# A change to a kernel

A Trainium2 kernel in raw Bass. Each change is traced through the code before it is run; then its result is given, and at the end why.

## The inputs

From the reference program:

~~~python
kernel_name = 'mk_vit_tower_cls_d1_tok_img256_3e24b0'
~~~

The reference program's inputs, by name, type and shape:

~~~text
x: float32 [32, 256, 64, 64]
cls_tok: float32 [1, 1, 256]
L0_tok_ln_q_w: float32 [256]
L0_tok_ln_q_b: float32 [256]
L0_tok_Wq: float32 [256, 256]
L0_tok_ln_kv_w: float32 [256]
L0_tok_ln_kv_b: float32 [256]
L0_tok_Wkv: float32 [512, 256]
L0_tok_proj_w: float32 [256, 256]
L0_tok_proj_b: float32 [256]
L0_attn_W_ih: float32 [256, 256]
L0_attn_W_hh: float32 [256, 256]
L0_attn_b_ih: float32 [256]
L0_attn_b_hh: float32 [256]
L0_ffn_router_w: float32 [8, 256]
L0_ffn_w1: float32 [8, 256, 256]
L0_ffn_b1: float32 [8, 256]
L0_ffn_w2: float32 [8, 256, 256]
L0_ffn_b2: float32 [8, 256]
~~~

## The kernel

This version passes the check below. Parts that the changes do not touch are left out, as marked.

~~~python
from contextlib import ExitStack
import concourse.bass as bass
from concourse import mybir
P = 128
F32 = mybir.dt.float32
F16 = mybir.dt.float16
ALU = mybir.AluOpType
ACT = mybir.ActivationFunctionType
X = mybir.AxisListType.X
B, C, IMG, STRIDE = 32, 256, 64, 4
HEADS, E = 8, 8
NPIX = STRIDE * STRIDE
D = C // HEADS
CC = C // P
TOKS = (IMG // STRIDE) ** 2
UNITS = B * TOKS // P
HALVES = TOKS // P
GP = P // NPIX
G = P // GP
PIX = P * NPIX
XBUF = 4
TS = 4
SUB = TS * NPIX
SUBS = PIX // SUB
XPARTS = 4
WSC = 64.0
EPS = 1e-5
XC = 3
T_ALL = UNITS + 1
SIZES = [30, 25, 10]
GROUPS = range(len(SIZES))
FIRST = [sum(SIZES[:g]) for g in GROUPS]
WIDE = 2 * P
TILES = [(2 * P * n + E * (WIDE - 1)) // WIDE for n in SIZES]
TILES_ALL = sum(TILES)
NT, NMAX = max(TILES), max(SIZES)
RX = 2
ROUND = 12582912.0
class Turn:
    width = 1
    def __init__(self, j, k):
        self.j, self.k = j, k
        self.two = k % 2
    def count(self, per, plus):
        return self.j * (self.width * per) + (self.k * per + plus)
class Unit(Turn):
    width = XBUF
    def __init__(self, j, k):
        super().__init__(j, k)
        self.x = k % XBUF
        self.c = k % XC
    def before(self, n=1):
        return Unit(self.j, self.k - n)
def wait(eng, sem, unit, per, plus):
    v = unit.count(per, plus)
    if isinstance(v, int) and v <= 0:
        return
    eng.wait_ge(sem, v)
def wait_all(eng, waits):
    values = [(sem, unit.count(per, plus)) for sem, unit, per, plus in waits]
    for _, v in values:
        eng.compute_val(v)
    for sem, v in values:
        if not isinstance(v, int) or v > 0:
            eng.wait_ge(sem, v)
def over_slots(eng, slot):
    for k in range(UNITS + 5):
        slot(eng, Unit(0, k), k < UNITS, 0 < k <= UNITS, 1 < k <= UNITS + 1, 2 < k <= UNITS + 2, k > 3)
def group_of(t):
    return [g for g in GROUPS if FIRST[g] <= t][-1]
def pieces_now(k):
    return [(g, k - FIRST[g] - SIZES[g] - 4) for g in GROUPS[:-1] if 0 <= k - FIRST[g] - SIZES[g] - 4 < 8]
def scatter_now(k):
    first = FIRST[0] + SIZES[0] + 4 + 8
    return [t for t in (2 * (k - first), 2 * (k - first) + 1) if 0 <= t < SIZES[0]]
def vit_tower(nc, xc_in, xp_in, cls_tok, ln_q_w, ln_q_b, wqT, ln_kv_w, ln_kv_w_col, ln_kv_b, wk, wvT, projT, proj_b,
              wihT, whhT, b_ih, b_hh, routerT, w1, b1, w2, b2, ident_in, spread_in, fold_in, pick_in, own_in, iota_in, tri_in, tile_in, before_in, out):
    base_dram = nc.dram_tensor("base_dram", [T_ALL, P, C], F32, kind="Internal").ap()
    rows_dram = nc.dram_tensor("rows_dram", [T_ALL, P, C], F32, kind="Internal").ap()
    xs_dram = [nc.dram_tensor(f"xs{g}_dram", [TILES[g] * WIDE, C], F32, kind="Internal").ap() for g in GROUPS]
    ys_dram = [nc.dram_tensor(f"ys{g}_dram", [TILES[g] * WIDE, C], F32, kind="Internal").ap() for g in GROUPS]
    ctx = ExitStack()
    with ctx:
        def sb(name, shape, dt=F32):
            return ctx.enter_context(nc.sbuf_tensor(name, shape, dt))
        def sem(name):
            return ctx.enter_context(nc.semaphore(name))
# ... lines 88 to 102 left out
        ones16 = sb("ones16", [P, P], F16)
        lg_all = sb("lg_all", [P, T_ALL, E])
        chain_s = sb("chain_s", [P, 7, NMAX * E])
        oh16 = sb("oh16", [P, NMAX, E], F16)
# ... lines 107 to 111 left out
        ec = sb("ec", [P, NT])
        gate = [sb(f"gate{i}", [P, T_ALL]) for i in range(2)]
        slot_u = [sb(f"slot{i}", [P, T_ALL], mybir.dt.uint32) for i in range(2)]
        etab = [sb(f"etab{g}", [P, TILES[g]], mybir.dt.int32) for g in GROUPS]
        kept16 = [x[:, :, :].rearrange("p g c -> p (g c)").bitcast(F16).rearrange("p (h e c n) -> p h e c n", h=2, e=E, c=CC)
                  for x in xp_kept]
        w1h, w1l, w2h, w2l = kept16[0][:, 0], kept16[0][:, 1], kept16[1][:, 0], kept16[1][:, 1]
        stage_a = ExitStack()
        def sa(name, shape, dt=F32):
            return stage_a.enter_context(nc.sbuf_tensor(name, shape, dt))
# ... lines 122 to 182 left out
        tokT = sa("tokT", [P, CC, P])
        xrow = [sa(f"xrow{i}", [P, C]) for i in range(RX)]
        pbank = [ctx.enter_context(nc.psum_tensor(f"bank{i}", [P, 512], F32)) for i in range(8)]
        FB, SB, AB, RB, BIG = pbank[0], pbank[1], pbank[2], pbank[3], pbank[4:8]
        names = """consts_in mem_set prep_pe prep_act prep_dve cls_pe cls_dve cls_pool w_ready
            rT_ps rT_done q_stat q_var q_ve_done q_rs_done rn_done rc_done rn_ps rnT_done q_ps qT_done u_ps u_done
            st_done px_ve_done px_done wide_done own_done rep_ps rep_done s_ps s_masked c_ps sc_done c_max c_sub ex_done
# ... lines 190 to 192 left out
            tri_done ones_set route le_done oh_done rk_ps rk_done slots_done tab etab_done w_hi w_lo""".split()
        s = {n: sem(n) for n in names}
        xc_sem = [sem(f"xc{i}_in") for i in range(XC)]
        base_out = [sem(f"base{i}_out") for i in range(2)]
        row_out = [sem(f"row{i}_out") for i in range(2)]
        clear = [sem(f"rows{g}_clear") for g in GROUPS]
        xrow_in = [sem(f"xrow{i}_in") for i in range(RX)]
        sent = [sem(f"xrow{i}_sent") for i in range(RX)]
        w1_in, w2_in = sem("w1_in"), sem("w2_in")
        xp_sem = [sem(f"xp{i}_in") for i in range(XBUF)]
        stage = xc[2][:, :, :].rearrange("p c (h n) -> p (c h) n", n=C)
        raw_q, raw_v, sv, wk32, raw_wk = [stage[:, n * CC:(n + 1) * CC, :] for n in range(5)]
# ... lines 205 to 215 left out
        NCONST = 25
        tokens = ExitStack()
        block = tokens.enter_context(nc.Block())
        def unit_number(eng, u, ahead=0):
            n = u.j * XBUF + (u.k + ahead)
            return n if isinstance(n, int) else eng.snap(n, min_val=0, max_val=UNITS - 1)
        def wait_xc(eng, u):
            eng.wait_ge(xc_sem[u.c], XPARTS * 16 * (u.k // XC + 1))
        def wait_xp(eng, u):
            eng.wait_ge(xp_sem[u.x], XPARTS * (u.j * 16 + (u.k // XBUF + 1) * 16))
        def load_xc(sp, i, n):
            for q in range(XPARTS):
                c, h = q // 2, q % 2 * (PIX // 2)
                sp.dma_start(xc[i][:, c, h:h + PIX // 2], xc_in[n, :, c, h:h + PIX // 2]).then_inc(xc_sem[i], 16)
        def load_xp(sp, i, n):
            for q in range(XPARTS):
                g = slice(q * G // XPARTS, (q + 1) * G // XPARTS)
                sp.dma_start(xp[i][:, g, :], xp_in[n, :, g, :]).then_inc(xp_sem[i], 16)
        def row_ready(eng, t):
            for p in range(2):
                eng.wait_ge(row_out[p], 16 * len(range(p, FIRST[group_of(t)] + SIZES[group_of(t)], 2)))
        def load_row(sp, t, xrow=xrow, xrow_in=xrow_in, sent=sent, first=0):
            i, n = (t - first) % len(xrow), (t - first) // len(xrow)
            if n > 0:
                sp.wait_ge(sent[i], 32 * n)
            row_ready(sp, t)
            sp.dma_start(xrow[i][:, :], rows_dram[t]).then_inc(xrow_in[i], 16)
        def scatter(pool, t, xrow=xrow, xrow_in=xrow_in, sent=sent, first=0):
            g = group_of(t)
            i, q = (t - first) % len(xrow), (t - first) // len(xrow)
            n = B if t == UNITS else P
            pool.wait_ge(s["slots_done"], g + 1)
            pool.wait_ge(clear[g], 16 * ((2 * TILES[g] + 2) // 3))
            pool.wait_ge(xrow_in[i], 16 * (q + 1))
            for k in range(2):
                pool.indirect_dma_start(xs_dram[g], bass.IndirectOffsetOnAxis(ap=slot_u[k][0:n, t:t + 1], axis=0),
                                        xrow[i][0:n, :], None).then_inc(sent[i], 16)
        def chain_views(g):
            n = SIZES[g]
            S = {k: chain_s[:, i, 0:n * E].rearrange("p (t e) -> p t e", e=E)
                 for i, k in enumerate("ls le pb eq cand oh1 oh2".split())}
            S["p2"], S["rk"] = S["ls"], S["le"]
            T = {k: v[:, 0:n] for k, v in tiny.items()}
            return n, S, T
        def route_exp(act, g):
            n, S, T = chain_views(g)
            act.wait_ge(s["route"], ROUTE * g + 2)
            act.activation(S["le"], S["ls"], ACT.Exp).then_inc(s["le_done"], 1)
        def route_ranks(pe, g, bank):
            n = SIZES[g]
            o = bank[:, 256:256 + (n + 1) * E]
            ahead = lambda i: oh16[:, i, :].unsqueeze(1).to_broadcast([P, n - i, E])
# ... lines 268 to 274 left out
        def ranks_out(act, g, bank):
            n = (SIZES[g] + 1) * E
            act.wait_ge(s["rk_ps"], g + 1)
            act.activation(ranks_s[:, 0:n], bank[:, 256:256 + n], ACT.Copy).then_inc(s["rk_done"], 1)
        def route_piece(dve, g, part):
# ... lines 280 to 284 left out
            def step(ins):
                done[0] += 1
                ins.then_inc(s["route"], 1)
                dve.wait_ge(s["route"], done[0])
            def best(prob, m):
                step(dve.tensor_reduce(T[m], S[prob], X, ALU.max))
                step(dve.tensor_tensor(S["eq"], S[prob], over(T[m]), ALU.is_equal))
                step(dve.tensor_tensor(S["cand"], S["eq"], io, ALU.mult))
            def where(i, oh):
                step(dve.tensor_reduce(T[i], S["cand"], X, ALU.min))
                step(dve.tensor_tensor(S[oh], io, over(T[i]), ALU.is_equal))
            if part == 0:
                dve.wait_ge(s["lg_done"], b)
                lg = lg_all[:, a:b, :]
                step(dve.tensor_reduce(T["lmx"], lg, X, ALU.max))
                step(dve.tensor_tensor(S["ls"], lg, over(T["lmx"]), ALU.subtract))
            if part == 1:
# ... lines 302 to 310 left out
            if part == 3:
# ... lines 312 to 315 left out
                step(dve.tensor_tensor(T["msum"], T["m1"], T["m2"], ALU.add))
                step(dve.tensor_scalar(T["mcl"], T["msum"], 1e-12, None, ALU.max))
                step(dve.reciprocal(T["mrec"], T["mcl"]))
            if part == 4:
# ... lines 320 to 341 left out
        PARTS = [0, 2, 8, 14, 19, 21, 27, 33, 33]
        ROUTE = PARTS[-1]
        def experts_of(dve, g):
            n = TILES[g]
            ge = chain_s[:, 0:3, :].rearrange("p a n -> p (a n)")[:, 0:n * E].rearrange("p (t e) -> p t e", e=E)
            dve.tensor_tensor(cnt["upto"][:, :], cnt["off"][:, :], cnt["kf"][:, :], ALU.add).then_inc(s["tab"], 1)
# ... lines 348 to 357 left out
        def _(sp):
            row_of = lambda a, n: a.partition_broadcast(n)
            loads = [(ident[:, :], ident_in), (spread[:, :], spread_in), (fold[:, :], fold_in),
# ... lines 361 to 374 left out
                     (before8[:, :, :], before_in.rearrange("p (a b) -> p a b", b=E))]
            assert len(loads) == NCONST
            for dst, src in loads:
                sp.dma_start(dst, src).then_inc(s["consts_in"], 16)
            sp.dma_start(b1_s[:, :, :], b1.rearrange("p (e c) -> p e c", e=E)).then_inc(s["consts_in"], 16)
            load_xp(sp, 0, 0)
            load_xc(sp, 0, 0)
# ... lines 382 to 386 left out
            load_xp(sp, 3, 3)
            pieces = [(g, q, min(q + 3, 2 * TILES[g])) for g in GROUPS for q in range(0, 2 * TILES[g], 3)]
            sp.wait_ge(s["zero_set"], 1)
            def clear_rows(sp, n):
                g, q, e = pieces[n]
                sp.dma_start(xs_dram[g][q * P:e * P, :].rearrange("(k p) r -> p k r", p=P),
                             zero[:, :].unsqueeze(1).to_broadcast([P, e - q, C])).then_inc(clear[g], 16)
            def slot(sp, u, front, mid, back, end, late):
                v, t = u.before(), u.k - 4
                if mid and 0 <= u.k - 2 < len(pieces):
                    clear_rows(sp, u.k - 2)
                for q in scatter_now(u.k):
# ... lines 399 to 402 left out
                if u.k == UNITS - 1:
                    sp.wait_ge(s["s_ps"], UNITS - 2)
                    for e in range(E):
                        sp.dma_start(w1_in_s[:, e, :, :], w1[e].rearrange("(c p) n -> p c n", p=P)).then_inc(w1_in, 16)
                if u.k == UNITS:
                    sp.wait_ge(s["s_ps"], UNITS - 1)
                    for e in range(E):
                        sp.dma_start(w2_in_s[:, e, :, :], w2[e].rearrange("(c p) n -> p c n", p=P)).then_inc(w2_in, 16)
                if mid and v.k + XBUF < UNITS:
                    wait(sp, s["z_ps"], v, 2, 2)
# ... lines 413 to 419 left out
            for p in range(2):
                sp.wait_ge(base_out[p], 16 * len(range(p, T_ALL, 2)))
                sp.wait_ge(row_out[p], 16 * len(range(p, T_ALL, 2)))
        @block.gpsimd
        def _(pool):
# ... lines 425 to 435 left out
            def mean_scale(pool, u):
                wait(pool, s["q_ve_done"], u, 1, 1)
                pool.tensor_tensor(q_rs[:, :], q_ve[:, :], half_neg[:, 0:1], ALU.pow).then_inc(s["q_rs_done"], 1)
            def mean_base(pool, u):
                wait(pool, s["rT_done"], u, 1, 1)
                if isinstance(u.j, int) and u.j * XBUF + u.k == 0:
                    pool.wait_ge(s["w_ready"], 2)
                wait(pool, s["h_done"], u, 1, -3)
                pool.tensor_tensor(rc[u.x][:, :], rT[:, :], cvec[:, :], ALU.add).then_inc(s["rc_done"], 1)
# ... lines 445 to 456 left out
            def token_scale(pool, w):
                wait(pool, s["h_ve_done"], w, 1, 1)
                pool.tensor_tensor(h_rs[:, :], h_ve[:, :], half_neg[:, 0:1], ALU.pow).then_inc(s["h_rs_done"], 1)
            def keep_cls(pool, z):
                wait(pool, s["hT_done"], z, 2, 2)
                b = z.j * HALVES + z.k // HALVES
                pool.tensor_copy(clsH[:, :, bass.ds(b, 1)], hT[0][:, :, P:P + 1]).then_inc(s["clsH_done"], 1)
            def route_scale(pool, t):
                pool.wait_ge(s["e_ve"], t + 1)
                pool.tensor_tensor(ers[:, :], eve[:, :], half_neg[:, 0:1], ALU.pow).then_inc(s["e_rs"], 1)
            def route_base(pool, t):
                pool.wait_ge(s["tok_done"], t + 1)
                pool.tensor_tensor(h2[t % 2][:, :], h2[t % 2][:, :], tok[t % 2][:, :], ALU.add).then_inc(s["base_done"], 1)
# ... lines 470 to 488 left out
        def _(act):
            act.wait_ge(s["consts_in"], 16 * (NCONST + 1))
            act.wait_ge(s["mem_set"], 6)
            for m in range(CC):
# ... lines 493 to 499 left out
            def mean_out(act, u):
                wait(act, s["rT_ps"], u, 1, 1)
                wait(act, s["rc_done"], u, 1, 0)
                wait(act, s["rn_done"], u, 1, 0)
                act.activation(rT[:, :], FB[:, 0:C], ACT.Copy).then_inc(s["rT_done"], 1)
            def rn_out(act, u):
                wait(act, s["rn_ps"], u, 1, 1)
                act.activation(rnT[:, :, :].rearrange("p c t -> p (c t)"), FB[:, 0:C], ACT.Copy).then_inc(s["rnT_done"], 1)
            def q_out(act, u):
                wait(act, s["q_ps"], u, 1, 1)
                for m in range(CC):
                    act.activation(qT[:, m, :], FB[:, m * P:(m + 1) * P], ACT.Identity, bias=qb_col[:, m:m + 1]).then_inc(s["qT_done"], 1)
            def u_out(act, u):
                wait(act, s["u_ps"], u, 1, 1)
                wait(act, s["s_ps"], u, 1, -1)
                uv = u_s[u.two][:, :, :, :, :].rearrange("p c g (m k) t -> p k m (c g) t", k=4)
                for k in range(4):
                    act.activation(uv[:, k, :, :, :], BIG[k][:, :].rearrange("p (m a t) -> p m a t", m=CC, t=TS),
                                   ACT.Copy).then_inc(s["u_done"], 1)
            def rep_out(act, u):
                wait(act, s["rep_ps"], u, 1, 1)
                wait(act, s["sc_done"], u, 1, 0)
                act.activation(rs_rep[:, :], SB[:, 0:P], ACT.Copy).then_inc(s["rep_done"], 1)
            def exps(act, v):
                wait(act, s["c_sub"], v, 1, 1)
                act.activation(ex[:, :, :], sc[:, :, :], ACT.Exp).then_inc(s["ex_done"], 1)
            def z_out(act, v, fills):
                for f in fills:
                    r, half = f % 2, f // 2
                    wait(act, s["z_ps"], v, 2, half + 1)
                    act.activation(z_s[:, r, 2 * half:2 * half + 2, :].rearrange("p a c -> p (a c)"), BIG[2 * r + half][:, :],
                                   ACT.Copy).then_inc(s["z_done"], 1)
            def zT_out(act, w, f):
                r, c = f // 2, f % 2
                wait(act, s["zt_ps"], w, 4, f + 1)
                act.activation(zT[:, c, :, :].rearrange("p h (a r t) -> p r h a t", r=2, t=TS)[:, r, :, :, :],
                               BIG[f][:, :].rearrange("p (a h t) -> p h a t", h=HEADS, t=TS), ACT.Copy).then_inc(s["zT_done"], 1)
            def a_out(act, w):
                wait(act, s["a_ps"], w, 1, 1)
                act.activation(aT[:, :, :].rearrange("p c t -> p (c t)"), AB[:, 0:C], ACT.Copy, scale=C ** 0.5).then_inc(s["aT_done"], 1)
            def xn_out(act, z):
                wait(act, s["nt_ps"], z, 1, 1)
                wait(act, s["h_ps"], z, 1, 0)
                act.activation(xnT[:, :, 0:P], RB[:, 0:C].rearrange("p (c t) -> p c t", t=P), ACT.Copy).then_inc(s["xnT_done"], 1)
            def hidden(act, z):
                wait(act, s["h_ps"], z, 1, 1)
                n = P + 1 if z.two == 0 else P
                if z.two == 0:
                    b = z.j * HALVES + z.k // HALVES
                    if not (isinstance(b, int) and b == 0):
                        act.wait_ge(s["clsH_done"], b)
                for m in range(CC):
                    act.activation(hT[z.two][:, m, 0:n], RB[:, m * 256:m * 256 + n], ACT.Tanh,
                                   bias=rnn_b[:, m:m + 1]).then_inc(s["hT_done"], 1)
            def route_turned(act, t):
                act.wait_ge(s["et_ps"], t + 1)
                act.wait_ge(s["lg_ps"], t)
                act.activation(tokT[:, :, :].rearrange("p c t -> p (c t)"), FB[:, 0:C], ACT.Copy).then_inc(s["tokT_done"], 1)
            def route_logits(act, t):
                act.wait_ge(s["lg_ps"], t + 1)
                act.activation(lg_all[:, t, :], FB[:, 256:256 + E], ACT.Copy).then_inc(s["lg_done"], 1)
            def weights_high(act, k):
                if k == 0:
                    act.wait_ge(s["z_ps"], 2 * (UNITS - 3))
                    act.wait_ge(w1_in, 16 * E)
                if k == 2:
                    act.wait_ge(s["z_ps"], 2 * (UNITS - 2))
                    act.wait_ge(w2_in, 16 * E)
                src, dst = (w1_in_s, w1h) if k < 2 else (w2_in_s, w2h)
                for e in range(k % 2 * 4, k % 2 * 4 + 4):
                    act.activation(dst[:, e, :, :], src[:, e, :, :], ACT.Copy, scale=WSC).then_inc(s["w_hi"], 1)
# ... lines 571 to 613 left out
        def _(pe):
            mm = pe.matmul
            pe.wait_ge(s["consts_in"], 16 * (NCONST + 1))
            pe.wait_ge(s["mem_set"], 6)
            for m in range(CC):
# ... lines 619 to 642 left out
            def means(pe, u):
                wait_xp(pe, u)
                wait(pe, s["qT_done"], u, 2, 0)
                wait(pe, s["lg_done"], u, 1, -4)
                ranked = sum(FIRST[g] + SIZES[g] + 4 + 4 < u.k for g in GROUPS[:-1])
                if ranked:
                    pe.wait_ge(s["rk_done"], ranked)
                for q in range(4):
                    for k in range(4):
                        last = mm(FB[32 * k:32 * k + 32, 0:C], spread[:, 24 - 8 * q:56 - 8 * q], xp[u.x][:, 4 * k + q, :],
                                  start=(q == 0), stop=(q == 3))
                last.then_inc(s["rT_ps"], 1)
            def turn_rn(pe, u):
                wait(pe, s["rn_done"], u, 1, 1)
                for c in range(CC):
                    last = pe.transpose(FB[:, c * P:(c + 1) * P], rn[:, c * P:(c + 1) * P], ident[:, :])
                last.then_inc(s["rn_ps"], 1)
            def queries(pe, u):
                wait(pe, s["rnT_done"], u, 1, 1)
                for m in range(CC):
                    for c in range(CC):
                        last = mm(FB[:, m * P:(m + 1) * P], wq_s[:, c, m * P:(m + 1) * P], rnT[:, c, :],
                                  start=(c == 0), stop=(c == CC - 1))
                last.then_inc(s["q_ps"], 1)
            def project(pe, u, back):
                wait(pe, s["qT_done"], u, 2, 2)
                if back:
                    wait(pe, s["zT_done"], u, 4, -4)
                for m in range(CC):
                    for c in range(CC):
                        for k in range(4):
                            last = mm(BIG[k][:, (m * CC + c) * P:(m * CC + c + 1) * P], wk_s[32 * k:32 * k + 32, m, c * P:(c + 1) * P],
                                      qT[32 * k:32 * k + 32, m, :], start=True, stop=True)
                last.then_inc(s["u_ps"], 1)
            def turn_rs(pe, u):
                wait(pe, s["wide_done"], u, 1, 1)
                wait(pe, s["pd_done"], u, 1, 0)
                pe.transpose(SB[:, 0:P], rs_wide[:, :, :].rearrange("p g h -> p (g h)"), ident[:, :]).then_inc(s["rep_ps"], 1)
# ... lines 681 to 693 left out
            def fold_patches(pe, v):
                wait(pe, s["s_masked"], v, 1, 1)
                for n in range(4):
                    last = mm(SB[32 * n:32 * n + 32, 0:P], pick[:, :], sm[:, 2 * n:2 * n + 2, :].rearrange("p r n -> p (r n)"),
                              start=True, stop=True)
                last.then_inc(s["c_ps"], 1)
            def turn_p(pe, v):
                wait(pe, s["p_done"], v, 1, 1)
                pe.transpose(SB[:, 0:P], pr[:, :, :].rearrange("p t n -> p (t n)"), ident[:, :]).then_inc(s["pt_ps"], 1)
# ... lines 703 to 717 left out
            def turn_z(pe, w, f):
                r, c = f // 2, f % 2
                wait(pe, s["z_done"], w, 4, 3 + r)
                for n in range(4):
                    last = pe.transpose(BIG[f][:, n * P:(n + 1) * P], z_s[:, r, n, c * P:(c + 1) * P], ident[:, :])
                last.then_inc(s["zt_ps"], 1)
# ... lines 724 to 733 left out
            def project_out(pe, w):
                wait(pe, s["aT_done"], w, 1, 1)
                for c in range(CC):
                    last = mm(AB[:, 0:C], aT[:, c, :], pj_s[:, c, :], start=(c == 0), stop=(c == CC - 1))
                last.then_inc(s["pj_ps"], 1)
            def turn_xn(pe, z):
                wait(pe, s["xn_done"], z, 1, 1)
                wait(pe, s["h2_done"], z, 1, 0)
                for c in range(CC):
                    last = pe.transpose(RB[:, c * P:(c + 1) * P], xn[:, c * P:(c + 1) * P], ident[:, :])
                last.then_inc(s["nt_ps"], 1)
# ... lines 745 to 755 left out
            def turn_h(pe, z):
                wait(pe, s["hT_done"], z, 2, 2)
                for c in range(CC):
                    last = pe.transpose(RB[:, c * P:(c + 1) * P], hT[z.two][:, c, 0:P], ident[:, :])
                last.then_inc(s["ht_ps"], 1)
            def turn_tok(pe, t):
                pe.wait_ge(s["tok_done"], t + 1)
                if t + 4 < UNITS:
                    pe.wait_ge(s["qT_done"], 2 * (t + 5))
                for c in range(CC):
                    last = pe.transpose(FB[:, c * P:(c + 1) * P], tok[t % 2][:, c * P:(c + 1) * P], ident[:, :])
                last.then_inc(s["et_ps"], 1)
            def logits(pe, t):
                pe.wait_ge(s["tokT_done"], t + 1)
                for c in range(CC):
                    last = mm(FB[:, 256:256 + E], tokT[:, c, :], rw_s[:, c, :], start=(c == 0), stop=(c == CC - 1))
                last.then_inc(s["lg_ps"], 1)
            def turn_cls(pe):
                pe.wait_ge(s["clsH_done"], B)
                pe.wait_ge(s["h2_done"], UNITS)
                for c in range(CC):
                    last = pe.transpose(RB[0:B, c * P:(c + 1) * P], clsH[:, c, :], ident[:, :])
                last.then_inc(s["cls_turned"], 1)
# ... lines 779 to 830 left out
        def _(dve):
            n = [0]
            def chain(ins):
                n[0] += 1
                ins.then_inc(s["prep_dve"], 1)
                dve.wait_ge(s["prep_dve"], n[0])
            dve.wait_ge(s["consts_in"], 16 * (NCONST + 1))
            for c in range(CC):
                chain(dve.tensor_scalar(wq_s[:, c, :], raw_q[:, c, :], lq_w[:, c:c + 1], None, ALU.mult))
# ... lines 840 to 859 left out
            def stats(dve, u, pairs):
                for j in pairs:
                    if j == 0:
                        wait_xp(dve, u)
                        wait(dve, s["px_ve_done"], u, 1, 0)
                    dve.bn_stats(st[:, j, :], xp[u.x][:, 2 * j:2 * j + 2, :].rearrange("p i c -> p c i")).then_inc(s["st_done"], 1)
            def pixel_var(dve, u):
                wait(dve, s["st_done"], u, 8, 8)
                dve.tensor_scalar(px_ve[:, :].rearrange("p (j i) -> p j i", i=2), st[:, :, 2::3], C * EPS, None,
                                  ALU.add).then_inc(s["px_ve_done"], 1)
            def mean_stats(dve, u):
                wait(dve, s["rn_done"], u, 1, 0)
                wait(dve, s["rT_done"], u, 1, 1)
                dve.bn_stats(qst[:, :], rT[:, :]).then_inc(s["q_stat"], 1)
                wait(dve, s["q_stat"], u, 1, 1)
                dve.memset(held[:, :], 0.0)
                dve.bn_aggr(qmv[:, :], qst[:, :]).then_inc(s["q_var"], 1)
                wait(dve, s["q_var"], u, 1, 1)
                dve.tensor_scalar(q_ve[:, :], qmv[:, 1:2], EPS, None, ALU.add).then_inc(s["q_ve_done"], 1)
            def mean_norm(dve, u):
                wait(dve, s["q_rs_done"], u, 1, 1)
                wait(dve, s["rn_ps"], u, 1, 0)
                dve.tensor_scalar(rn[:, :], rT[:, :], qmv[:, 0:1], q_rs[:, 0:1], ALU.subtract, ALU.mult).then_inc(s["rn_done"], 1)
            def unmask(dve, v):
                wait(dve, s["s_ps"], v, 1, 1)
                dve.tensor_tensor(sm[:, :, :], SB[:, :].rearrange("p (a n) -> p a n", n=SUB),
                                  fold[:, :].unsqueeze(1).to_broadcast([P, SUBS // 4, SUB]), ALU.mult).then_inc(s["s_masked"], 1)
            def logits_in(dve, v):
                wait(dve, s["c_ps"], v, 1, 1)
                wait(dve, s["rep_done"], v, 1, 1)
                dve.tensor_tensor(sc[:, :, :].rearrange("p t n -> p (t n)"), SB[:, 0:P], rs_rep[:, :], ALU.mult).then_inc(s["sc_done"], 1)
                wait(dve, s["sc_done"], v, 1, 1)
                dve.tensor_reduce(mx[:, :], sc[:, :, :], X, ALU.max).then_inc(s["c_max"], 1)
                wait(dve, s["c_max"], v, 1, 1)
                dve.tensor_tensor(sc[:, :, :], sc[:, :, :], mx[:, :].unsqueeze(2).to_broadcast([P, GP, NPIX]),
                                  ALU.subtract).then_inc(s["c_sub"], 1)
            def total(dve, v):
                wait(dve, s["ex_done"], v, 1, 1)
                dve.tensor_reduce(den[:, :], ex[:, :, :], X, ALU.add).then_inc(s["p_sum"], 1)
            def divide(dve, v):
                wait(dve, s["p_sum"], v, 1, 1)
                dve.reciprocal(rden[:, :], den[:, :]).then_inc(s["p_rec"], 1)
                wait(dve, s["p_rec"], v, 1, 1)
                dve.tensor_tensor(pr[:, :, :], ex[:, :, :], rden[:, :].unsqueeze(2).to_broadcast([P, GP, NPIX]),
                                  ALU.mult).then_inc(s["p_done"], 1)
            def spread_p(dve, v):
                wait(dve, s["pt_ps"], v, 1, 1)
                wait(dve, s["own_done"], v, 1, 1)
                wait(dve, s["z_ps"], v, 2, 0)
                dve.tensor_tensor(pd[:, :, :, :],
                                  SB[:, 0:P].rearrange("p (g h) -> p g h", h=HEADS).unsqueeze(3).to_broadcast([P, G, HEADS, TS]),
                                  rs_own[v.two][:, :, :].unsqueeze(2).to_broadcast([P, G, HEADS, TS]), ALU.mult).then_inc(s["pd_done"], 1)
            def token_stats(dve, w):
                wait(dve, s["pj_ps"], w, 1, 1)
                wait(dve, s["rc_done"], w, 1, 1)
                wait(dve, s["h2_done"], w, 1, -1)
                dve.tensor_tensor(h_s[w.two][:, :], AB[:, 0:C], rc[w.x][:, :], ALU.add).then_inc(s["h_done"], 1)
                wait(dve, s["h_done"], w, 1, 1)
                dve.bn_stats(hst[:, :], h_s[w.two][:, :]).then_inc(s["h_stat"], 1)
                wait(dve, s["h_stat"], w, 1, 1)
                wait(dve, s["xn_done"], w, 1, 0)
                dve.memset(held[:, :], 0.0)
                dve.bn_aggr(hmv[:, :], hst[:, :]).then_inc(s["h_var"], 1)
                wait(dve, s["h_var"], w, 1, 1)
                dve.tensor_scalar(h_ve[:, :], hmv[:, 1:2], EPS, None, ALU.add).then_inc(s["h_ve_done"], 1)
            def token_norm(dve, z):
                wait(dve, s["h_rs_done"], z, 1, 1)
                wait(dve, s["nt_ps"], z, 1, 0)
                dve.tensor_scalar(xn[:, :], h_s[z.two][:, :], hmv[:, 0:1], h_rs[:, 0:1], ALU.subtract,
                                  ALU.mult).then_inc(s["xn_done"], 1)
            def token_out(dve, z):
                wait(dve, s["ht_ps"], z, 1, 1)
                if z.k >= 2:
                    dve.wait_ge(base_out[z.two], 16 * (z.k // 2))
                dve.tensor_tensor(h2[z.two][:, :], RB[:, 0:C], h_s[z.two][:, :], ALU.add).then_inc(s["h2_done"], 1)
            def cls_out(dve):
                dve.wait_ge(s["cls_turned"], 1)
                dve.wait_ge(base_out[0], 16 * UNITS // 2)
                dve.tensor_tensor(h2[0][0:B, :], RB[0:B, 0:C], cls_row[:, :], ALU.add).then_inc(s["h2_done"], 1)
            def route_stats(dve, t):
                dve.wait_ge(s["h2_done"], t + 1)
                dve.bn_stats(est[:, :], h2[t % 2][:, :]).then_inc(s["e_stat"], 1)
                dve.wait_ge(s["e_stat"], t + 1)
                dve.memset(held[:, :], 0.0)
                dve.bn_aggr(emv[:, :], est[:, :]).then_inc(s["e_var"], 1)
                dve.wait_ge(s["e_var"], t + 1)
                dve.tensor_scalar(eve[:, :], emv[:, 1:2], EPS, None, ALU.add).then_inc(s["e_ve"], 1)
            def route_norm(dve, t):
                dve.wait_ge(s["e_rs"], t + 1)
                if t >= 2:
                    dve.wait_ge(s["base_done"], t - 1)
                    dve.wait_ge(row_out[t % 2], 16 * (t // 2))
                    dve.wait_ge(s["et_ps"], t - 1)
                dve.tensor_scalar(tok[t % 2][:, :], h2[t % 2][:, :], emv[:, 0:1], ers[:, 0:1], ALU.subtract,
                                  ALU.mult).then_inc(s["tok_done"], 1)
            def weights_low(dve, k):
                src, hi, lo = (w1_in_s, w1h, w1l) if k < 2 else (w2_in_s, w2h, w2l)
                for e in range(k % 2 * 4, k % 2 * 4 + 4):
                    dve.wait_ge(s["w_hi"], 4 * k + e % 4 + 1)
                    dve.scalar_tensor_tensor(lo[:, e, :, :], src[:, e, :, :], WSC, hi[:, e, :, :], ALU.mult,
                                             ALU.subtract).then_inc(s["w_lo"], 1)
            def slot(dve, u, front, mid, back, end, late):
                v, w, z = u.before(), u.before(2), u.before(3)
                if u.k == UNITS + 4:
                    cls_out(dve)
                if front:
                    stats(dve, u, [0, 1, 2])
                    mean_stats(dve, u)
                    stats(dve, u, [3, 4])
                    mean_norm(dve, u)
                if late:
                    route_stats(dve, u.k - 4)
                if mid:
                    unmask(dve, v)
                if end:
                    token_norm(dve, z)
                if front:
                    stats(dve, u, [5])
                if mid:
                    logits_in(dve, v)
                if front:
                    stats(dve, u, [6])
                if mid:
                    total(dve, v)
                    divide(dve, v)
                if front:
                    stats(dve, u, [7])
                    pixel_var(dve, u)
                if late:
                    route_norm(dve, u.k - 4)
                if mid:
                    spread_p(dve, v)
                if back:
                    token_stats(dve, w)
                if end:
                    token_out(dve, z)
                for g, part in pieces_now(u.k):
                    route_piece(dve, g, part)
                if u.k > UNITS:
                    weights_low(dve, u.k - UNITS - 1)
            over_slots(dve, slot)
        tokens.close()
        stage_a.close()
        N = TILES_ALL
        BEFORE = [sum(TILES[:g]) for g in GROUPS]
        XT, AHEAD, RF, RX2, YS = 8, 5, 5, 4, 5
        xrow2 = [sb(f"xrow2_{i}", [P, C]) for i in range(RX2)]
        b2_rep = sb("b2_rep", [P, E, C])
        xt = [sb(f"xt{i}", [P, 2, C]) for i in range(XT)]
        xT = [sb(f"xT{i}", [P, 2, CC, WIDE], F16) for i in range(3)]
        g32 = [sb(f"g32_{i}", [P, CC, WIDE]) for i in range(2)]
        gh = [sb(f"gh{i}", [P, CC, WIDE], F16) for i in range(3)]
        gl = [sb(f"gl{i}", [P, CC, WIDE], F16) for i in range(2)]
        y_s = [sb(f"y_s{i}", [P, 2, C]) for i in range(YS)]
        y1 = [sb(f"y1_{i}", [P, C]) for i in range(RF)]
        y2 = [sb(f"y2_{i}", [P, C]) for i in range(RF)]
        hb = [sb(f"hb{i}", [P, C]) for i in range(RF)]
        mid = [sb(f"mid{i}", [P, C]) for i in range(2)]
        fin = [sb(f"fin{i}", [P, C]) for i in range(RF)]
        TT, L1, Y, RK = pbank[0:2], pbank[2:5], pbank[5:7], pbank[7]
        names = "tt_ps xl_done xT_done l1_ps g_done gl_done y_ps y_done f_mid f_done".split()
        s.update({n: sem("e_" + n) for n in names})
        b2_in = sem("e_b2_in")
        xrow2_in = [sem(f"e_xrow{i}_in") for i in range(RX2)]
        sent2 = [sem(f"e_xrow{i}_sent") for i in range(RX2)]
        x_in = xp_sem + xc_sem + [sem(f"e_x{i}_in") for i in range(XT - XBUF - XC)]
        x_before = [XPARTS * 16 * len(range(i, UNITS, XBUF)) for i in range(XBUF)]
        x_before += [XPARTS * 16 * len(range(i, UNITS, XC)) for i in range(XC)] + [0] * (XT - XBUF - XC)
        y_out = [sem(f"e_y{i}_out") for i in range(YS)]
        ga_in = [sem(f"e_ga{i}_in") for i in range(RF)]
        hb_in = [sem(f"e_hb{i}_in") for i in range(RF)]
        out_done = [sem(f"e_out{i}") for i in range(RF)]
        def tile_of(k):
            g = [g for g in GROUPS if BEFORE[g] <= k][-1]
            return g, k - BEFORE[g]
        def rows_of(t):
            return B if t == UNITS else P
        ready, final_step = [0.0], {}
        for t in range(T_ALL):
            ready.append(max(ready[-1] + 0.75, BEFORE[group_of(t)] + TILES[group_of(t)] + 3.0))
            if ready[-1] < N:
                final_step[t] = int(ready[-1]) + 1
        def finals_at(k, lag):
            return [t for t, step in final_step.items() if step + lag == k]
        LATE = range(len(final_step), T_ALL)
        rest = range(SIZES[0], T_ALL)
        def piece_at(k):
            return k // 2 - 1 if k % 2 == 0 and 0 <= k // 2 - 1 < 8 else None
        experts = ExitStack()
        block2 = experts.enter_context(nc.Block())
        @block2.sync
        def _(sp):
            def load_x(sp, k):
                g, j = tile_of(k)
                if j == 0 and g == 0:
                    for q in range(RX):
                        sp.wait_ge(sent[q], 32 * len(range(q, SIZES[0], RX)))
                if j == 0 and g > 0:
                    for q in range(RX2):
                        sp.wait_ge(sent2[q], 32 * len(range(q, FIRST[g] + SIZES[g] - SIZES[0], RX2)))
                if k >= XT:
                    sp.wait_ge(s["tt_ps"], k - XT + 1)
                src = xs_dram[g][j * WIDE:(j + 1) * WIDE, :].rearrange("(p i) c -> p i c", i=2)
                sp.dma_start(xt[k % XT][:, :, :], src).then_inc(x_in[k % XT], 16)
            def store_y(sp, k):
                g, j = tile_of(k)
                sp.wait_ge(s["y_done"], k + 1)
                dst = ys_dram[g][j * WIDE:(j + 1) * WIDE, :].rearrange("(p i) c -> p i c", i=2)
                sp.dma_start(dst, y_s[k % YS][:, :, :]).then_inc(y_out[k % YS], 16)
            def load_base(sp, t):
                if t >= RF:
                    sp.wait_ge(s["f_mid"], t - RF + 1)
                sp.dma_start(hb[t % RF][:, :], base_dram[t]).then_inc(hb_in[t % RF], 16)
            def store_out(sp, t):
                sp.wait_ge(s["f_done"], t + 1)
                dst = out[:, 0, :] if t == UNITS else out[t // HALVES, 1 + t % HALVES * P:1 + (t % HALVES + 1) * P, :]
                sp.dma_start(dst, fin[t % RF][0:rows_of(t), :]).then_inc(out_done[t % RF], 16)
            load_x(sp, 0)
            load_x(sp, 1)
            sp.dma_start(b2_rep[:, :, :], b2.partition_broadcast(P)).then_inc(b2_in, 16)
            for k in range(2, AHEAD):
                load_x(sp, k)
            for k in range(N + 1):
                if k + AHEAD < N:
                    load_x(sp, k + AHEAD)
                if 0 <= k - 1 < N:
                    store_y(sp, k - 1)
                for t in finals_at(k, -4):
                    load_base(sp, t)
                for t in finals_at(k, 3):
                    store_out(sp, t)
            for t in sorted(t for t, step in final_step.items() if step + 3 > N):
                store_out(sp, t)
            for t in LATE:
                load_base(sp, t)
                if t - 3 in LATE:
                    store_out(sp, t - 3)
            for t in LATE[-3:]:
                store_out(sp, t)
            for q in range(RF):
                sp.wait_ge(out_done[q], 16 * len(range(q, T_ALL, RF)))
        @block2.gpsimd
        def _(pool):
            def gather(pool, t):
                g = group_of(t)
                n, q = rows_of(t), t % RF
                if t == FIRST[g]:
                    for i in range(YS):
                        pool.wait_ge(y_out[i], 16 * len(range(i, BEFORE[g] + TILES[g], YS)))
                if t >= RF:
                    pool.wait_ge(s["f_done"], t - RF + 1)
                for k, y in enumerate((y1, y2)):
                    pool.indirect_dma_start(y[q][0:n, :], None, ys_dram[g],
                                            bass.IndirectOffsetOnAxis(ap=slot_u[k][0:n, t:t + 1], axis=0)).then_inc(ga_in[q], 16)
            ring = (xrow2, xrow2_in, sent2, SIZES[0])
            for t in rest[:RX2 - 1]:
                load_row(pool, t, *ring)
            for t in rest:
                scatter(pool, t, *ring)
                if t + RX2 - 1 in rest:
                    load_row(pool, t + RX2 - 1, *ring)
            for t in range(T_ALL):
                gather(pool, t)
        @block2.scalar
        def _(act):
            def turned(act, k):
                act.wait_ge(s["tt_ps"], k + 1)
                if k >= 3:
                    act.wait_ge(s["l1_ps"], k - 2)
                act.activation(xT[k % 3][:, 0, :, :], TT[k % 2][:, :].rearrange("p (c n) -> p c n", c=CC),
                               ACT.Copy).then_inc(s["xT_done"], 1)
            def gelus(act, k):
                g, j = tile_of(k)
                if j == 0:
                    act.wait_ge(s["etab_done"], g + 1)
                e = act.value_load(etab[g][0:1, j:j + 1], min_val=0, max_val=E - 1)
                act.wait_ge(s["l1_ps"], k + 1)
                if k >= 2:
                    act.wait_ge(s["gl_done"], k - 1)
                if k >= 3:
                    act.wait_ge(s["y_ps"], k - 2)
                for m in range(CC):
                    for dst in (g32[k % 2], gh[k % 3]):
                        act.activation(dst[:, m, :], L1[k % 3][:, m * WIDE:(m + 1) * WIDE], ACT.Gelu,
                                       bias=b1_s[:, bass.ds(e, 1), m:m + 1].rearrange("p e n -> p (e n)"),
                                       scale=1.0 / WSC).then_inc(s["g_done"], 1)
            for k in range(-4, N):
                if k + 4 < N:
                    turned(act, k + 4)
                if 0 <= k + 2 < N:
                    gelus(act, k + 2)
                if piece_at(k) == 0:
                    route_exp(act, len(SIZES) - 1)
                if piece_at(k) == 4:
                    ranks_out(act, len(SIZES) - 1, RK)
        @block2.tensor
        def _(pe):
            mm = pe.matmul
            def turn_x(pe, k):
                pe.wait_ge(x_in[k % XT], x_before[k % XT] + 16 * (k // XT + 1))
                if k >= 2:
                    pe.wait_ge(s["xl_done"], k - 1)
                for q in range(CC):
                    for i in range(2):
                        last = pe.transpose(TT[k % 2][:, (2 * q + i) * P:(2 * q + i + 1) * P],
                                            xt[k % XT][:, i, q * P:(q + 1) * P], ident[:, :])
                last.then_inc(s["tt_ps"], 1)
            def expert(pe, k):
                g, j = tile_of(k)
                if j == 0:
                    pe.wait_ge(s["etab_done"], g + 1)
                return pe.value_load(etab[g][0:1, j:j + 1], min_val=0, max_val=E - 1)
            def first(pe, k, e):
                pe.wait_ge(s["xl_done"], k + 1)
                if k >= 3:
                    pe.wait_ge(s["g_done"], 4 * (k - 2))
                for m in range(CC):
                    o = L1[k % 3][:, m * WIDE:(m + 1) * WIDE]
                    for c in range(CC):
                        wh = w1h[:, bass.ds(e, 1), c, m * P:(m + 1) * P].rearrange("p e n -> p (e n)")
                        wl = w1l[:, bass.ds(e, 1), c, m * P:(m + 1) * P].rearrange("p e n -> p (e n)")
                        xh, xl = xT[k % 3][:, 0, c, :], xT[k % 3][:, 1, c, :]
                        mm(o, wh, xh, start=(c == 0), stop=False)
                        mm(o, wh, xl, start=False, stop=False)
                        last = mm(o, wl, xh, start=False, stop=(c == CC - 1))
                last.then_inc(s["l1_ps"], 1)
            def second(pe, k, e):
                pe.wait_ge(s["gl_done"], k + 1)
                if k >= 2:
                    pe.wait_ge(s["y_done"], k - 1)
                for i in range(2):
                    o = Y[k % 2][:, i * C:(i + 1) * C]
                    for m in range(CC):
                        h, l = gh[k % 3][:, m, i * P:(i + 1) * P], gl[k % 2][:, m, i * P:(i + 1) * P]
                        wh = w2h[:, bass.ds(e, 1), m, :].rearrange("p e n -> p (e n)")
                        wl = w2l[:, bass.ds(e, 1), m, :].rearrange("p e n -> p (e n)")
                        mm(o, h, wh, start=(m == 0), stop=False)
                        mm(o, h, wl, start=False, stop=False)
                        last = mm(o, l, wh, start=False, stop=(m == CC - 1))
                last.then_inc(s["y_ps"], 1)
            pe.wait_ge(s["w_lo"], 2 * E)
            chosen = {}
            for k in range(-4, N):
                if k + 4 < N:
                    turn_x(pe, k + 4)
                if 0 <= k + 2 < N:
                    first(pe, k + 2, chosen[k + 2])
                if piece_at(k) == 4:
                    route_ranks(pe, len(SIZES) - 1, RK)
                if k >= 0:
                    second(pe, k, chosen.pop(k))
                if 0 <= k + 3 < N:
                    chosen[k + 3] = expert(pe, k + 3)
        @block2.vector
        def _(dve):
            def halves(dve, k):
                dve.wait_ge(s["g_done"], 4 * k + 4)
                if k >= 2:
                    dve.wait_ge(s["y_ps"], k - 1)
                dve.tensor_tensor(gl[k % 2][:, :, :], g32[k % 2][:, :, :], gh[k % 3][:, :, :],
                                  ALU.subtract).then_inc(s["gl_done"], 1)
            def low(dve, k):
                dve.wait_ge(s["xT_done"], k + 1)
                dve.tensor_tensor(xT[k % 3][:, 1, :, :], TT[k % 2][:, :].rearrange("p (c n) -> p c n", c=CC),
                                  xT[k % 3][:, 0, :, :], ALU.subtract).then_inc(s["xl_done"], 1)
            def y_in(dve, k):
                g, j = tile_of(k)
                if k == 0:
                    dve.wait_ge(b2_in, 16)
                e = dve.value_load(etab[g][0:1, j:j + 1], min_val=0, max_val=E - 1)
                dve.wait_ge(s["y_ps"], k + 1)
                if k >= YS:
                    dve.wait_ge(y_out[k % YS], 16 * (k // YS))
                dve.scalar_tensor_tensor(y_s[k % YS][:, :, :], Y[k % 2][:, :].rearrange("p (i c) -> p i c", i=2), 1.0 / WSC,
                                         b2_rep[:, bass.ds(e, 1), :].to_broadcast([P, 2, C]),
                                         ALU.mult, ALU.add).then_inc(s["y_done"], 1)
            def final(dve, t):
                n, q = rows_of(t), t % RF
                dve.wait_ge(ga_in[q], 32 * (t // RF + 1))
                dve.wait_ge(hb_in[q], 16 * (t // RF + 1))
                dve.scalar_tensor_tensor(mid[t % 2][0:n, :], y1[q][0:n, :], gate[0][0:n, t:t + 1], hb[q][0:n, :], ALU.mult,
                                         ALU.add).then_inc(s["f_mid"], 1)
                dve.wait_ge(s["f_mid"], t + 1)
                if t >= RF:
                    dve.wait_ge(out_done[q], 16 * (t // RF))
                dve.scalar_tensor_tensor(fin[q][0:n, :], y2[q][0:n, :], gate[1][0:n, t:t + 1], mid[t % 2][0:n, :], ALU.mult,
                                         ALU.add).then_inc(s["f_done"], 1)
            for k in range(-4, N + 1):
                if 0 <= k - 1 < N:
                    y_in(dve, k - 1)
                if 0 <= k + 1 < N:
                    halves(dve, k + 1)
                if 0 <= k + 4 < N:
                    low(dve, k + 4)
                if piece_at(k) is not None:
                    route_piece(dve, len(SIZES) - 1, piece_at(k))
                for t in finals_at(k, 0):
                    final(dve, t)
            for t in LATE:
                final(dve, t)
        experts.close()
def kernel(x, cls_tok, L0_tok_ln_q_w, L0_tok_ln_q_b, L0_tok_Wq, L0_tok_ln_kv_w, L0_tok_ln_kv_b, L0_tok_Wkv,
           L0_tok_proj_w, L0_tok_proj_b, L0_attn_W_ih, L0_attn_W_hh, L0_attn_b_ih, L0_attn_b_hh,
           L0_ffn_router_w, L0_ffn_w1, L0_ffn_b1, L0_ffn_w2, L0_ffn_b2):
    import numpy as np
    import concourse.bacc as bacc
    from concourse import mybir as mb
    from concourse.bass_utils import run_bass_kernel_spmd
    h = IMG // STRIDE
    xg = np.asarray(x).reshape(B, C // P, P, h, STRIDE, h, STRIDE).transpose(0, 3, 2, 1, 5, 4, 6)
    xg = xg.reshape(B, HALVES, h // HALVES, P, C // P, h, NPIX).transpose(0, 1, 3, 4, 2, 5, 6).reshape(UNITS, P, C // P, PIX)
    xpix = xg.reshape(UNITS, P, C // P, G, P).transpose(0, 4, 3, 2, 1).reshape(UNITS, P, G, C)
    pix = np.arange(P)
    def col(a):
        return np.asarray(a).reshape(C // P, P).T
    arrays = {
        "xg": xg, "xpix": xpix, "cls_tok": np.asarray(cls_tok).reshape(C),
        "ln_q_w": col(L0_tok_ln_q_w), "ln_q_b": col(L0_tok_ln_q_b), "wqT": np.asarray(L0_tok_Wq).T,
        "ln_kv_w": L0_tok_ln_kv_w, "ln_kv_w_col": col(L0_tok_ln_kv_w), "ln_kv_b": col(L0_tok_ln_kv_b),
        "wk": np.asarray(L0_tok_Wkv)[:C], "wvT": np.asarray(L0_tok_Wkv)[C:].T,
        "projT": np.asarray(L0_tok_proj_w).T, "proj_b": L0_tok_proj_b,
        "wihT": np.asarray(L0_attn_W_ih).T, "whhT": np.asarray(L0_attn_W_hh).T,
        "b_ih": col(L0_attn_b_ih), "b_hh": col(L0_attn_b_hh),
        "routerT": np.asarray(L0_ffn_router_w).T, "w1": L0_ffn_w1,
        "b1": np.asarray(L0_ffn_b1).reshape(E * (C // P), P).T, "w2": L0_ffn_w2, "b2": L0_ffn_b2,
        "ident_in": np.eye(P, dtype=np.float32),
        "spread_in": (pix[:, None] // NPIX + 24 == np.arange(56)[None, :]).astype(np.float32) / NPIX,
        "fold_in": (pix[:, None] % TS == np.arange(SUB)[None, :] // NPIX).astype(np.float32),
        "pick_in": (pix[:, None] // TS == np.arange(32)[None, :]).astype(np.float32),
        "own_in": (pix[:, None] // NPIX % TS == np.arange(TS)[None, :]).astype(np.float32),
        "iota_in": np.tile(np.arange(E, dtype=np.float32) - E, (P, 1)),
        "tri_in": (pix[:, None] < pix[None, :]).astype(np.float32),
        "tile_in": np.tile(np.arange(P, dtype=np.float32), (P, 1)),
        "before_in": np.tile((np.arange(E)[None, :] < np.arange(E)[:, None]).astype(np.float32).reshape(-1), (P, 1)),
    }
    arrays = {k: np.ascontiguousarray(v) for k, v in arrays.items()}
    nc = bacc.Bacc("TRN2", target_bir_lowering=False, num_devices=1)
    args = [nc.dram_tensor(k, v.shape, mb.dt.from_np(v.dtype), kind="ExternalInput").ap() for k, v in arrays.items()]
    out = nc.dram_tensor("tower_out", (B, TOKS + 1, C), mb.dt.from_np(np.dtype("float32")), kind="ExternalOutput").ap()
    vit_tower(nc, *args, out)
    r = run_bass_kernel_spmd(nc, [arrays], core_ids=[0])
    return r.results[0]["tower_out"]
~~~

## The check

Each version is built for the chip and then run in the instruction-level simulator with its race detector on. The run must end, and the outputs must be finite and agree with the reference within bounds. A version can fail by a data race, a semaphore race, a deadlock, NaN or inf, wrong values, a read of memory that it has not written, or a refusal by the build. The simulator fills memory that was never written with NaN and refuses most reads of bytes that still belong to an earlier tile.

## Change 1, to the kernel above

~~~diff
--- before.py
+++ after.py
@@ -1002,7 +1002,7 @@
         stage_a.close()
         N = TILES_ALL
         BEFORE = [sum(TILES[:g]) for g in GROUPS]
-        XT, AHEAD, RF, RX2, YS = 8, 5, 5, 4, 5
+        XT, AHEAD, RF, RX2, YS = 8, 5, 8, 4, 5
         xrow2 = [sb(f"xrow2_{i}", [P, C]) for i in range(RX2)]
         b2_rep = sb("b2_rep", [P, E, C])
         xt = [sb(f"xt{i}", [P, 2, C]) for i in range(XT)]
@@ -1026,9 +1026,12 @@
         x_before = [XPARTS * 16 * len(range(i, UNITS, XBUF)) for i in range(XBUF)]
         x_before += [XPARTS * 16 * len(range(i, UNITS, XC)) for i in range(XC)] + [0] * (XT - XBUF - XC)
         y_out = [sem(f"e_y{i}_out") for i in range(YS)]
-        ga_in = [sem(f"e_ga{i}_in") for i in range(RF)]
+        ga_in = sent + [sem(f"e_ga{i}_in") for i in range(RF - RX)]
+        ga_before = [32 * len(range(q, SIZES[0], RX)) for q in range(RX)] + [0] * (RF - RX)
         hb_in = [sem(f"e_hb{i}_in") for i in range(RF)]
-        out_done = [sem(f"e_out{i}") for i in range(RF)]
+        out_done = clear + xrow_in + [w1_in, w2_in, s["consts_in"]]
+        out_before = [16 * ((2 * TILES[g] + 2) // 3) for g in GROUPS]
+        out_before += [16 * len(range(q, SIZES[0], RX)) for q in range(RX)] + [16 * E, 16 * E, 16 * (NCONST + 1)]
         def tile_of(k):
             g = [g for g in GROUPS if BEFORE[g] <= k][-1]
             return g, k - BEFORE[g]
@@ -1036,7 +1039,7 @@
             return B if t == UNITS else P
         ready, final_step = [0.0], {}
         for t in range(T_ALL):
-            ready.append(max(ready[-1] + 0.75, BEFORE[group_of(t)] + TILES[group_of(t)] + 3.0))
+            ready.append(max(ready[-1] + 0.82, BEFORE[group_of(t)] + TILES[group_of(t)] + 3.5))
             if ready[-1] < N:
                 final_step[t] = int(ready[-1]) + 1
         def finals_at(k, lag):
@@ -1092,12 +1095,12 @@
                 store_out(sp, t)
             for t in LATE:
                 load_base(sp, t)
-                if t - 3 in LATE:
-                    store_out(sp, t - 3)
-            for t in LATE[-3:]:
+                if t - 5 in LATE:
+                    store_out(sp, t - 5)
+            for t in LATE[-5:]:
                 store_out(sp, t)
             for q in range(RF):
-                sp.wait_ge(out_done[q], 16 * len(range(q, T_ALL, RF)))
+                sp.wait_ge(out_done[q], out_before[q] + 16 * len(range(q, T_ALL, RF)))
         @block2.gpsimd
         def _(pool):
             def gather(pool, t):
@@ -1235,13 +1238,13 @@
                                          ALU.mult, ALU.add).then_inc(s["y_done"], 1)
             def final(dve, t):
                 n, q = rows_of(t), t % RF
-                dve.wait_ge(ga_in[q], 32 * (t // RF + 1))
+                dve.wait_ge(ga_in[q], ga_before[q] + 32 * (t // RF + 1))
                 dve.wait_ge(hb_in[q], 16 * (t // RF + 1))
                 dve.scalar_tensor_tensor(mid[t % 2][0:n, :], y1[q][0:n, :], gate[0][0:n, t:t + 1], hb[q][0:n, :], ALU.mult,
                                          ALU.add).then_inc(s["f_mid"], 1)
                 dve.wait_ge(s["f_mid"], t + 1)
                 if t >= RF:
-                    dve.wait_ge(out_done[q], 16 * (t // RF))
+                    dve.wait_ge(out_done[q], out_before[q] + 16 * (t // RF))
                 dve.scalar_tensor_tensor(fin[q][0:n, :], y2[q][0:n, :], gate[1][0:n, t:t + 1], mid[t % 2][0:n, :], ALU.mult,
                                          ALU.add).then_inc(s["f_done"], 1)
             for k in range(-4, N + 1):
~~~

### Trace

1. The hunks in order.
 - RF goes from 5 to 8: `y1`, `y2`, `hb`, `fin` get 8 slots each, as does `hb_in`.
 - `ga_in` becomes the two `sent` semaphores plus 6 new ones, with offsets `ga_before`. `out_done` becomes `clear + xrow_in + [w1_in, w2_in, consts_in]`, with offsets `out_before`.
 - `ready` uses 0.82 and 3.5, so `final_step` and LATE change.
 - SP's late stores lag by 5 instead of 3, and its closing wait takes the offset.
 - `final` on VectorE adds both offsets.

2. Constants. UNITS = 32*256/128 = 64 and T_ALL = 65. TILES: (7680+2040)//256 = 37, (6400+2040)//256 = 32, (2560+2040)//256 = 17. N = 86 and BEFORE = 0, 37, 69. Both lists need length 8: `ga_in` has 2+6, `ga_before` 2+6, `out_done` 3+2+3, `out_before` 3+2+3. The lengths agree.

3. Are the residual counts exact?
 - `clear[g]`: `range(0, 2*TILES[g], 3)` has 25, 22 and 12 pieces. The formula (2T+2)//3 gives 25, 22, 12. The 59 pieces go out at u.k = 2..60, inside `mid`.
 - `xrow_in`: 30 rows over 2 slots give 15 each, so 240. `scatter_now` starts at k = 42 and ends at 56, covering t = 0..29.
 - `sent`: two scatters per row, 32*15 = 480, the value `load_x(0)` waits for.
 - `w1_in` and `w2_in`: 8 DMAs each, 128.
 - `consts_in`: 25 constants plus b1, 416. Lines 382 to 386 are left out, but every engine waits for 16*(NCONST+1). No printed line adds a further increment.

4. Can gather increments on `sent[0]` meet the older wait `sp.wait_ge(sent[q], 32 * len(range(q, SIZES[0], RX)))`? `gather(0)` first waits all five `y_out`. Those come from SP stores issued after `load_x(0)`, which has already passed 480. The first gather increment is therefore after that wait and after all scatter increments. The second ring uses `sent2`, so it adds nothing to `sent`.

5. Can output stores on `clear[1]` or `clear[2]` satisfy `pool.wait_ge(clear[g], ...)` early? These clears may still be unwaited when the first block ends: SP waits only `base_out` and `row_out`. In the second block GpSimd runs all scatters for t = 30..64, with waits of 352 and 192, and only then the gathers. A store needs `f_done`, which needs `final`, which needs `ga_in`. So store(0) is after every clear wait, and store(1), store(2) likewise. For `clear[0]` and `xrow_in` the scatters of the first block waited the full counts. `w1_in` and `w2_in` were waited by ScalarE before `w_hi`, on which VectorE's `w_lo` rests. Each old user is finished before the new one increments.

6. Slot reuse with 8 slots.
 - t = 8: `gather(8)` waits `f_done >= 1`, so final(0) has read y1[0] and y2[0] and has passed sent[0] >= 480+32 = 512. The two gathers of t = 8 bring it to 544, the value final(8) wants. One pair at a time counts on each semaphore.
 - `load_base(8)` waits `f_mid >= 1`, after the only read of hb[0].
 - final(8) waits clear[0] >= 400+16 before writing fin[0]; only store(0) supplies that 16.
 - The last, t = 64, q = 0: ga 480+288 = 768, hb 144, out 400+128 = 528. SP's closing wait is 400+16*9 = 544. For q = 7 the closing wait is 416+16*8 = 544.
 - `mid` keeps two slots: between the read of t-2 and the write of t stands the wait for `f_mid` of t-1 on the same VectorE queue. ScalarE/VectorE queues are strict FIFO, and that instruction was issued after the read.

7. Schedule. ready(0) = max(0.82, 40.5), so step 41. ready(29) = 40.5+23.78 = 64.28, step 65. ready(30) = 72.5, step 73. ready(46) = 72.5+13.12 = 85.62, step 86; ready(47) = 86.44 is not below 86. `final_step` covers 0..46 and LATE is 47..64. VectorE's loop ends with k = 86, so final(46) is reached.

8. Deadlock in the loop? At step 41 final(0) needs tile 36 stored, which SP does at k = 37, and all scatters issued. The last routing parts run on VectorE at k = 2..16, and the group's ranks at k = 10. `load_base(t)` stands four steps before the final; eight earlier rows lie at least 6 steps back, so the wanted `f_mid` comes from VectorE step s-6 or earlier while SP is at s-4. VectorE at s-6 needs x tile s-2, loaded by SP at s-7. `out_done` of t-8 comes from a store at SP step s-3 or earlier, before VectorE's step s; the store's own `f_done` is from s-6. final(30) at 73 needs tile 68, stored at SP step 69. SP at 73 waits `y_done` of tile 72, which `y_in(72)` gives earlier in VectorE step 73. No cycle appears.

9. Tail. Rows 43 and 44 have ready 83.16 and 83.98, step 84; 45 has 85 and 46 has 86. With lag 3 they exceed 86, so the sorted list stores 43..46 and the loop stored 0..42. LATE then loads 47..54 against finals up to 46, and starts store(47) at t = 52. `load_base(55)` needs f_mid 48, that is final(47), whose out wait is on store(39), already issued. final(55) needs store(47), issued at t = 52. In general `load_base(t)` depends on final(t-8), needing store(t-16), while SP has issued up to t-6. The loop stores 47..59 and `LATE[-5:]` stores 60..64: every row once.

10. Could gather(55) be stuck? It waits for stores of all 86 tiles; SP issues the last at k = 86, before LATE. VectorE runs `y_in(85)` at k = 86 before final(46), whose gather(46) lies before gather(55) and waits only `f_done >= 39`. It closes.

11. Space. The second block has xrow2 4, b2_rep 8, xt 16, xT 6, g32 4, gh 3, gl 2, y_s 10, four rings 32 and mid 2: 87 KiB, up 12. The kept fp16 weights are 32 KiB, and the printed persistent buffers (lg_all, chain_s, ones16, oh16 and small ones) about 12. The full total cannot be formed, yet it is far from about 208 KiB. Semaphores fall from 15 to 14.

12. Overlay of the freed stage. The larger rings reach 12 KiB further over it. Could a DMA of the first block still read there? Scatters from `xrow` are waited by `load_x(0)` before SP loads anything. Clears read `zero`, whose declaration is left out; y1 and y2 writes and the finals come after the clear waits. Of the larger rings, only the `hb` loads of rows 0 to 7 come without a wait that rests on the `clear[2]` wait of GpSimd. So this stays a small risk tied to where `zero` lies.

13. Weighing. The riskiest new access is an output store counting on `clear[2]`, which the first block leaves unwaited; it is closed by GpSimd issuing every `scatter` before `gather(0)`. Offsets, slots and tail stores agree. The remaining doubt is the unseen placement. The forecast is a pass.

Verdict before the run: it passes the check (chance of passing: 88 in 100).

### Result

The version passed the check. It also gave the right result on a Trainium2 chip.

## Why change 1 passed

A near version deadlocked:

~~~text
DeadlockException: Deadlock detected!
simulate(): machine quiescent with 6 timeline(s) still parked — deadlock:
  Core 0: DVE waits for SP, SP waits for DVE.
  Core 0: DVE is stuck at I-40141 (TensorScalarPtr, kernel.py:1246): consts_in (Sem100) is 496 and must be >= 512. SP I-25608 (DMACopy, kernel.py:1079) would add 16, but comes 1 instruction after I-25606, where SP is stuck; 2 more instructions would add to it.
  Core 0: SP is stuck at I-25606 (DMACopy, kernel.py:1075): e_f_mid (Sem214) is 56 and must be >= 57. DVE I-40144 (TensorScalarPtr, kernel.py:1241) would add 1, but comes 2 instructions after I-40141, where DVE is stuck; 8 more instructions would add to it.
[cut]
~~~

From that version to this one:

~~~diff
--- before.py
+++ after.py
@@ -1096,5 +1096,7 @@
             for t in LATE:
                 load_base(sp, t)
-            for t in LATE:
+                if t - 5 in LATE:
+                    store_out(sp, t - 5)
+            for t in LATE[-5:]:
                 store_out(sp, t)
             for q in range(RF):
~~~

The likeliest break was SP's late tail. With `RF` 8, `load_base(t)` waits for `f_mid` to reach t-7, which row t-8 supplies. `final(t)` waits through `out_done[q]` for the store of row t-8. LATE is 47..64.

The near version issued every late load before any late store. Its message fits exactly. VectorE stood in `final(55)`: q = 7, `consts_in` wanted 416 + 16*6 = 512. It held 416 + 16*5 = 496, from rows 7, 15, 23, 31 and 39. The missing 16 is the store of row 47, which is SP I-25608. SP stood before it at I-25606, `load_base(64)`, wanting `f_mid` 57, while VectorE had made 56 (rows 0..55). The 57th is I-40144 in `final(56)`, behind I-40141.

Here `if t - 5 in LATE:` with `store_out(sp, t - 5)` sends row 47 at t = 52, before `load_base(64)`. At any late load the stores up to t-6 are issued, and the `f_mid` it wants needs only stores up to t-17. `LATE[-5:]` sends 60..64.

The rule is from the code: each queue is in order, so a wait must not precede, on its own queue, the instruction its signal depends on. The simulator and a chip run both passed this version. The near version on a chip: not run.

The trace in hindsight. The forecast was right, and step 9 decided it: it names store(47) at t = 52 as what `final(55)` needs, the very pair of the near version's message. Step 9 is inexact where it says that `load_base(t)` needs store(t-16): `final(t-8)` raises `f_mid` before it waits for `out_done`, so the newest output store that the load rests on is store(t-17), through `final(t-9)`. For `load_base(55)` that is store(38), not store(39). The slip errs on the safe side.
Step 3 goes beyond the printed code in "every engine waits for 16*(NCONST+1)": printed lines show that wait on three engines only, ScalarE, TensorE and VectorE. GpSimd's opening lines are left out, and SP's printed lines show no such wait.
The base of 416 it used is confirmed by the message: 496 is 416 plus five stores.
Steps 11 and 12 rested on left-out declarations. The build settles the space doubt, and the race detector found no conflict over `zero` in the simulator. The chip run gave the right result but does not by itself prove that order.

To carry over. When a ring is deepened and its tail loop reordered, follow each late load's wait to the store it finally depends on, and check that this store is issued earlier on the same queue.
